# A change to a kernel

A Trainium2 kernel in Tile for eight cores. Each change is traced through the code before it is run; then its result is given, and at the end why.

## The inputs

From the reference program:

~~~python
kernel_name = 'mk_adj_resnorm_d4_adj_r2_d69749'
~~~

The reference program's inputs, by name, type and shape, before any split over the cores:

~~~text
x: bfloat16 [16, 512, 128]
adj: bfloat16 [16, 512, 512]
L0_gnn_eps: bfloat16 [1]
L0_gnn_W1: bfloat16 [128, 256]
L0_gnn_b1: bfloat16 [256]
L0_gnn_W2: bfloat16 [256, 128]
L0_gnn_b2: bfloat16 [128]
L1_gnn_w_se: bfloat16 [3, 128]
L1_gnn_b_se: bfloat16 [3]
L1_gnn_conv1_w: bfloat16 [128, 128, 1]
L1_gnn_bn1_g: bfloat16 [128]
L1_gnn_bn1_b: bfloat16 [128]
L1_gnn_bn1_m: bfloat16 [128]
L1_gnn_bn1_v: bfloat16 [128]
L1_gnn_conv2_w: bfloat16 [128, 128, 17]
L1_gnn_bn2_g: bfloat16 [128]
L1_gnn_bn2_b: bfloat16 [128]
L1_gnn_bn2_m: bfloat16 [128]
L1_gnn_bn2_v: bfloat16 [128]
L1_gnn_w_msg: bfloat16 [128, 128]
L1_gnn_b_msg: bfloat16 [128]
L1_gnn_w_ih: bfloat16 [384, 256]
L1_gnn_b_ih: bfloat16 [384]
L1_gnn_w_hh: bfloat16 [384, 128]
L1_gnn_b_hh: bfloat16 [384]
L2_gnn_W: bfloat16 [128, 128]
L2_gnn_a1: bfloat16 [128]
L2_gnn_a2: bfloat16 [128]
L2_gnn_g1: bfloat16 [512]
L2_gnn_b1: bfloat16 [512]
L2_gnn_g2: bfloat16 [512]
L2_gnn_b2: bfloat16 [512]
L2_gnn_g3: bfloat16 [128]
L2_gnn_b3: bfloat16 [128]
L3_gnn_W_w: bfloat16 [128, 128]
L3_gnn_W_b: bfloat16 [128]
L3_gnn_a_w: bfloat16 [256]
L3_gnn_a_b: bfloat16 [1]
~~~

## The kernel

This version passes the check below. Parts that the changes do not touch are left out, as marked.

~~~python
from contextlib import ExitStack
from concourse import mybir
from concourse.libnrt import get_dma_mask_from_physical
from concourse.replica_groups import PhysicalAddress, logical_to_physical_core_id
ALU = mybir.AluOpType
ACT = mybir.ActivationFunctionType
AX = mybir.AxisListType
BF = mybir.dt.bfloat16
F32 = mybir.dt.float32
LNEXP = "natural_log_exp_and_others"
GROUP = [list(range(8))]
def input_shard_spec():
    cores = ("core_a", "core_b", "hbm")
    return {"x": (cores, None, None), "adj": (cores, None, None)}
def kernel(tc, ins, outs):
    nc = tc.nc
    ins = {k: v[:] for k, v in ins.items()}
    x, adj = ins["x"], ins["adj"]
    out = outs[0][:]
    B, N, D, T = 2, 512, 128, 4
    SPLIT = 256
    with ExitStack() as stack, tc.sbuf_pool(name="const", bufs=1) as cp, tc.sbuf_pool(name="work", bufs=1) as wp, \
         tc.sbuf_pool(name="tmp", bufs=2) as tp, tc.sbuf_pool(name="tmq", bufs=3) as tq, tc.psum_pool(name="ps", bufs=8) as pp:
        def ps(name):
            return pp.tile([128, 512], F32, name=name, tag="ps")
        def mm(o, l, r, start, stop):
            nc.tensor.matmul(o, lhsT=l, rhs=r, start=start, stop=stop)
# ... lines 28 to 32 left out
        identf = cp.tile([128, 128], F32, name="identf")
# ... lines 34 to 36 left out
        rowsA = cp.tile([32, 128], BF, name="rowsA")
        rowsB = cp.tile([32, 128], BF, name="rowsB")
        onesd = cp.tile([128, 128], BF, name="onesd")
        nc.vector.memset(onesd[:], 1.0 / 128)
        ones = cp.tile([128, 512], BF, name="ones")
        nc.vector.memset(ones[:], 1.0)
        eps5 = cp.tile([128, 1], F32, name="eps5")
# ... lines 44 to 46 left out
        mhalf = cp.tile([128, 4], F32, name="mhalf")
        nc.vector.memset(mhalf[:], -0.5)
        ident = cp.tile([128, 128], BF, name="ident")
        nc.vector.tensor_copy(out=ident[:], in_=identf[:])
        nident = cp.tile([128, 128], BF, name="nident")
        nc.vector.tensor_scalar(out=nident[:], in0=identf[:], scalar1=-1.0, scalar2=None, op0=ALU.mult)
        Cm = cp.tile([128, 128], BF, name="Cm")
        nc.vector.tensor_scalar(out=Cm[:], in0=identf[:], scalar1=-1.0 / 128, scalar2=None, op0=ALU.add)
        hCm = cp.tile([128, 128], BF, name="hCm")
        nc.vector.tensor_scalar(out=hCm[:], in0=Cm[:], scalar1=0.5, scalar2=None, op0=ALU.mult)
        nhCm = cp.tile([128, 128], BF, name="nhCm")
        nc.vector.tensor_scalar(out=nhCm[:], in0=Cm[:], scalar1=-0.5, scalar2=None, op0=ALU.mult)
        hident = cp.tile([128, 128], BF, name="hident")
        nc.vector.tensor_scalar(out=hident[:], in0=identf[:], scalar1=0.5, scalar2=None, op0=ALU.mult)
        rows0 = cp.tile([3, 128], BF, name="rows0")
        W2 = cp.tile([128, 2, 128], BF, name="W2")
        nc.scalar.dma_start(out=W2[:], in_=ins["L0_gnn_W2"].rearrange("(k p) o -> p k o", p=128))
        xT = cp.tile([128, B, N], BF, name="xT")
        nc.sync.dma_start_transpose(out=xT[:].rearrange("p b n -> p (b n)").unsqueeze(1),
                                    in_=x.rearrange("b n d -> (b n) d"))
        adjT = cp.tile([128, B, T, N], BF, name="adjT")
        for h in range(2):
            nc.sync.dma_start_transpose(out=adjT[:, 0, 2 * h:2 * h + 2], in_=adj[0, :, h * 256:(h + 1) * 256])
        W1 = cp.tile([128, 256], BF, name="W1")
        nc.sync.dma_start(out=W1[:], in_=ins["L0_gnn_W1"])
        nc.sync.dma_start_transpose(out=adjT[:, 1], in_=adj[1])
        conv2n = cp.tile([128, 128, 17], BF, name="conv2n")
        nc.sync.dma_start(out=conv2n[:], in_=ins["L1_gnn_conv2_w"])
        epsc = cp.tile([128, 1], BF, name="epsc")
        colA, colB = {}, {}
        def load_rows(tile, idx, names, eng):
            k = 0
            for nm in names:
                v = ins[nm]
                n = v.shape[0] // 128
                eng.dma_start(out=tile[k:k + n, :], in_=v.rearrange("(t p) -> t p", p=128))
                idx[nm] = k
                k += n
            return k
        nc.gpsimd.dma_start(out=epsc[:], in_=ins["L0_gnn_eps"].unsqueeze(0).broadcast_to([128, 1]))
        load_rows(rows0, {}, ["L0_gnn_b1", "L0_gnn_b2"], nc.gpsimd)
        rows1 = cp.tile([4, 128], BF, name="rows1")
# ... lines 89 to 91 left out
        conv1T = cp.tile([128, 1, 128], BF, name="conv1T")
        nc.sync.dma_start_transpose(out=conv1T[:], in_=ins["L1_gnn_conv1_w"].rearrange("o c k -> o (c k)"))
        wmsgT = cp.tile([128, 1, 128], BF, name="wmsgT")
        nc.sync.dma_start_transpose(out=wmsgT[:], in_=ins["L1_gnn_w_msg"])
        wihT = cp.tile([128, 2, 384], BF, name="wihT")
        nc.sync.dma_start_transpose(out=wihT[:], in_=ins["L1_gnn_w_ih"])
        whhT = cp.tile([128, 1, 384], BF, name="whhT")
        nc.sync.dma_start_transpose(out=whhT[:], in_=ins["L1_gnn_w_hh"])
        wse3 = cp.tile([3, 128], BF, name="wse3")
        nc.scalar.dma_start(out=wse3[:], in_=ins["L1_gnn_w_se"])
        bmsg = cp.tile([128, 128], BF, name="bmsg")
        nc.scalar.dma_start(out=bmsg[:], in_=ins["L1_gnn_b_msg"].unsqueeze(0).broadcast_to([128, 128]))
        W2g = cp.tile([128, 128], BF, name="W2g")
        nc.sync.dma_start(out=W2g[:], in_=ins["L2_gnn_W"])
        W3 = cp.tile([128, 128], BF, name="W3")
# ... lines 107 to 109 left out
        W = 266
        h1 = wp.tile([128, B, 3 * W], BF, name="h1")
        nc.vector.memset(h1[:], 0.0)
        ws = cp.tile([128, 96], BF, name="ws")
        nc.vector.memset(ws[:], 0.0)
        mulL, mulR, bL, bR = [cp.tile([96, 1], F32, name=n) for n in ("mulL", "mulR", "bL", "bR")]
# ... lines 116 to 118 left out
        recv1 = cp.tile([128, 8, 16], F32, name="recv1")
        recv2 = cp.tile([128, B, 8, 24], F32, name="recv2")
        recv3 = cp.tile([128, 8, 12], F32, name="recv3")
        allout = cp.tile([128, B, 2, 8, 256], BF, name="allout")
        cc = stack.enter_context(tc.collective(
            replica_groups=GROUP, shared_outs=[recv1[:], recv2[:], recv3[:], allout[:]], sems=8))
        incs = {}
        def exchange(k, dst, src, wait=True):
            inc = incs[k] = cc.remote_dma_broadcast_einops(dst, src, remote_sem=cc.sems[k], repeat="R p f -> S p R f")
            if wait:
                cc.wait_inc(cc.sems[k], inc, acquire=[dst])
# ... lines 130 to 145 left out
        def dep(later, earlier):
            tc.add_manual_dep(later.ins, earlier.ins.name,
                              mybir.DependencyInfo(mybir.DependencyClass.NoSync, mybir.DependencyReason.DATA),
                              reason="table order")
        def layernorm_sq(yc, u, bias=None, n=512):
            sq = tp.tile([128, 512], BF, name=f"sq{u}", tag="lnsq")
            nc.scalar.activation(sq[:, 0:n], yc[:, 0:n], ACT.Square, **({} if bias is None else dict(bias=bias)))
            return yc, sq
        def layernorm_end(st, dst, u, bias=None, after=None, n=512, defer=False):
# ... lines 155 to 157 left out
            lv = tp.tile([128, 512], F32, name=f"lv{u}", tag="lnlv")
# ... lines 159 to 161 left out
            rs = tp.tile([128, 512], F32, name=f"rs{u}", tag="lnrs")
            def tail():
                last_exp.append(nc.scalar.activation(rs[:, 0:n], lv[:, 0:n], ACT.Exp, scale=-0.5))
            def mult():
                if bias is None:
                    nc.vector.tensor_tensor(out=dst, in0=yc[:, 0:n], in1=rs[:, 0:n], op=ALU.mult)
                else:
                    nc.vector.scalar_tensor_tensor(out=dst, in0=yc[:, 0:n], scalar=bias, in1=rs[:, 0:n], op0=ALU.add,
                                                   op1=ALU.mult)
# ... lines 171 to 174 left out
        def layernorm_pool(st, dst, u, n):
# ... lines 176 to 178 left out
            ys = tp.tile([128, 512], F32, name=f"ys{u}", tag="lnlv")
            vv = tp.tile([128, 4], F32, name=f"vv{u}", tag="vv")
            rs = tp.tile([128, 4], F32, name=f"rp{u}", tag="rp")
            hi = tp.tile([128, 4], BF, name=f"rh{u}", tag="rh")
            lo = tp.tile([128, 4], BF, name=f"rl{u}", tag="rlo")
# ... lines 184 to 187 left out
            def copy():
                nc.scalar.activation(ys[:, 0:n], yc[:, 0:n], ACT.Copy)
            def split():
                nc.vector.tensor_copy(out=hi[:, 0:k], in_=rs[:, 0:k])
                nc.vector.tensor_tensor(out=lo[:, 0:k], in0=rs[:, 0:k], in1=hi[:, 0:k], op=ALU.subtract)
            def finish():
                bc = ps(f"bc{u}")
                def mms():
                    for i in range(k):
                        o = bc[:, i * 128:(i + 1) * 128]
                        mm(o, hi[:, i:i + 1].broadcast_to([128, 128]), ident[:], True, False)
                        mm(o, lo[:, i:i + 1].broadcast_to([128, 128]), ident[:], False, True)
                def mul():
                    nc.vector.tensor_tensor(out=dst, in0=ys[:, 0:n], in1=bc[:, 0:n], op=ALU.mult)
                return mms, mul
            return copy, split, finish
        def warm(n, rhs=None):
            p = ps("warm")
            for _ in range(n):
                mm(p[:], ones[:, 0:128], ones[:] if rhs is None else rhs, True, True)
        x1 = wp.tile([128, B, N], BF, name="x1")
        xn = cp.tile([128, B, T, D], BF, name="xn")
        x2 = wp.tile([128, B, N], BF, name="x2")
        c0 = cp.tile([128, 3], F32, name="c0")
        b2b = cp.tile([128, 1], BF, name="b2b")
        b2c = cp.tile([128, 1], F32, name="b2c")
        eps1 = cp.tile([128, 1], F32, name="eps1")
        w2s = cp.tile([128, 2], F32, name="w2s")
        W2c = cp.tile([128, 2, 128], BF, name="W2c")
        conv2T = cp.tile([128, 17, 128], BF, name="conv2T")
        conv2S = cp.tile([128, 8, 128], BF, name="conv2S")
        cA = cp.tile([128, 32], F32, name="cA")
        def A(nm, i=0):
            return cA[:, colA[nm] + i:colA[nm] + i + 1]
        gb = cp.tile([128, 2], F32, name="gb")
        pool_order.close()
        ej = cp.tile([128, B, T], F32, name="ej")
        Wh = wp.tile([128, B, T, 128], BF, name="Wh")
        eib = wp.tile([128, B, N], BF, name="eib")
        pay1 = cp.tile([128, B, 2, T], F32, name="pay1")
        st = cp.tile([128, B, 2, 6], F32, name="st")
        ag = cp.tile([128, B, 2], F32, name="ag")
        sqa = cp.tile([128, B, T], F32, name="sqa")
        pst, pj = {}, {}
        def ei_part(i, b, lo, hi):
            pst[i] = ps(f"pst{i}")
            if b not in pj:
                pj[b] = ps(f"pj{b}")
            mm(pst[i][:, lo:hi], WgT[:, 256:384], x2[:, b, lo:hi], True, True)
            for t in range(lo // 128, hi // 128):
                mm(pj[b][:, t:t + 1], x2[:, b, t * 128:(t + 1) * 128], WgT[:, 128:129], True, True)
        def ei_stats(i, b, lo, hi):
            nc.vector.bn_stats(out=st[:, b, i % 2], in_=pst[i][:, lo:hi])
        def gather_ej(b, n):
            nc.vector.tensor_copy(out=ej[:, b], in_=pj[b][:, 0:T])
            nc.vector.bn_aggr(out=ag[:, b], in_=st[:, b, 0:n].rearrange("p a k -> p (a k)"))
        def moments():
            mean, var = [ag[:, :, k:k + 1].broadcast_to([128, B, T]) for k in range(2)]
            nc.vector.tensor_tensor(out=pay1[:, :, 0], in0=ej[:], in1=mean, op=ALU.add)
            nc.vector.tensor_tensor(out=sqa[:], in0=pay1[:, :, 0], in1=pay1[:, :, 0], op=ALU.mult)
            nc.vector.tensor_tensor(out=pay1[:, :, 1], in0=sqa[:], in1=var, op=ALU.add)
        def wh_mm(b):
            pwh[b] = ps(f"wh{b}")
            for t in range(T):
                mm(pwh[b][:, t * 128:(t + 1) * 128], x2[:, b, t * 128:(t + 1) * 128], WgT[:, 0:128], True, True)
        def wh_out(b):
            nc.scalar.activation(Wh[:, b].rearrange("p t o -> p (t o)"), pwh[b][:], ACT.Copy)
        def ei_out(b, src):
            nc.scalar.activation(eib[:, b], src[:], ACT.Copy)
        pwh = {}
        yc0, ycC, hT = {}, {}, {}
        def xnat(b):
            px = ps(f"pxn{b}")
            for t in range(T):
                mm(px[:, t * 128:(t + 1) * 128], xT[:, b, t * 128:(t + 1) * 128], ident[:], True, True)
            o = xn[:, b].rearrange("p t d -> p (t d)")
            if b == 0:
                nc.vector.tensor_copy(out=o, in_=px[:])
            else:
                nc.scalar.activation(o, px[:], ACT.Copy)
        H2 = (slice(0, 256), slice(256, 512))
        def l0_agg(b, t0, t1):
            if t0 == 0:
                agp[b] = ps(f"ag{b}")
            for t in range(t0, t1):
                mm(agp[b][:], xn[:, b, t], adjT[:, b, t], t == 0, t == T - 1)
        def l0_mix(b, sl):
            nc.vector.scalar_tensor_tensor(out=hT[b][:, sl], in0=xT[:, b, sl], scalar=eps1[:, 0:1], in1=agp[b][:, sl],
                                           op0=ALU.mult, op1=ALU.add)
        agp, hd, hps, half = {}, {}, {}, {}
        for b in range(B):
            hT[b] = cp.tile([128, 512], BF, name=f"hT{b}")
            for k in range(2):
                hd[b, k] = cp.tile([128, 512], BF, name=f"hd{b}{k}")
        def l0_hid(b, sl, u=""):
            n = sl.stop - sl.start
            for k in range(2):
                p = hps[b, k, u] = ps(f"hp{b}{k}{u}")
                mm(p[:, 0:n], W1[:, k * 128:(k + 1) * 128], hT[b][:, sl], True, True)
        def l0_act(b, sl, u=""):
            n = sl.stop - sl.start
            nc.scalar.activation(hd[b, 0][:, sl], hps[b, 0, u][:, 0:n], ACT.Relu, bias=c0[:, 0:1])
            nc.vector.tensor_scalar(out=hd[b, 1][:, sl], in0=hps[b, 1, u][:, 0:n], scalar1=c0[:, 1:2], scalar2=0.0,
                                    op0=ALU.add, op1=ALU.max)
        def l0_in(b, sl, u=""):
            yc0[b, u] = ps(f"yc0{b}{u}")
            mm(yc0[b, u][:, 0:sl.stop - sl.start], Cm[:], xT[:, b, sl], True, False)
        def l0_out(b, sl, u=""):
            for k in range(2):
                mm(yc0[b, u][:, 0:sl.stop - sl.start], W2c[:, k], hd[b, k][:, sl], False, k == 1)
        c2p = {}
        def conv_sum(j):
            pairs = conv2T[:, 2 * j:2 * j + 8].rearrange("p (j two) o -> p two j o", two=2)
            nc.gpsimd.tensor_tensor(out=conv2S[:, j:j + 4], in0=pairs[:, 0], in1=pairs[:, 1], op=ALU.add)
        def conv_w(g):
            n = min(4, 17 - g)
            p = c2p[g] = ps(f"c2p{g}")
            for k in range(n):
                mm(p[:, k * 128:(k + 1) * 128], conv2n[:, :, g + k], ident[:], True, True)
        def conv_out(g):
            n = min(4, 17 - g)
            o, i = conv2T[:, g:g + n].rearrange("p k o -> p (k o)"), c2p[g][:, 0:n * 128]
            if g != 4:
                nc.vector.tensor_copy(out=o, in_=i)
            else:
                nc.scalar.activation(o, i, ACT.Copy)
        def bn_fold(pre, cols, eng, v):
            s = cp.tile([128, 1], F32, name=pre + "s")
            c = cp.tile([128, 1], F32, name=pre + "c")
            def ln():
                nc.scalar.activation(s[:], v, ACT.Ln, bias=eps5[:, 0:1])
            def exp():
                last_exp.append(nc.scalar.activation(s[:], s[:], ACT.Exp, scale=-0.5))
            def fold():
                g, m, b = cols()
                eng.tensor_tensor(out=s[:], in0=s[:], in1=g, op=ALU.mult)
                eng.tensor_tensor(out=c[:], in0=s[:], in1=m, op=ALU.mult)
                eng.tensor_tensor(out=c[:], in0=b, in1=c[:], op=ALU.subtract)
            return s, c, ln, exp, fold
        with tc.manual_schedule(engines={mybir.EngineType.PE}):
# ... lines 328 to 356 left out
            cA1 = cp.tile([128, 4], F32, name="cA1")
# ... lines 358 to 391 left out
            def head_conv(b):
                p = ps(f"c1{b}")
                mm(p[:], conv1T[:, 0], x1[:, b], True, True)
                o = h1[:, b, 4:4 + 2 * (W + 1)].rearrange("p (two w) -> p two w", two=2)[:, :, 0:N // 2]
                nc.scalar.activation(o, p[:].rearrange("p (i two) -> p two i", two=2), ACT.Relu, scale=s1bn[:, 0:1],
                                     bias=c1bn[:, 0:1])
                e = W - 1
                nc.gpsimd.tensor_tensor(out=h1[:, b, 2 * W + 1:2 * W + e], in0=h1[:, b, 1:e], in1=h1[:, b, W + 1:W + e],
                                        op=ALU.add)
            def head_se(b):
                pL = ps(f"pL{b}")
                pR = ps(f"pR{b}")
                hLR[b] = pL, pR
                mm(pL[0:96], ws[:], x1[:, b], True, True)
                mm(pR[0:96], ws[:], x1[:, b], True, True)
            def head_out(b):
                pL, pR = hLR[b]
                sL = tq.tile([96, 512], BF, name=f"sL{b}", tag="sL", bufs=2)
                sR = tq.tile([96, 512], BF, name=f"sR{b}", tag="sR", bufs=2)
                nc.vector.tensor_scalar(out=sR[:], in0=pR[0:96], scalar1=mulR[:, 0:1], scalar2=bR[:, 0:1], op0=ALU.mult,
                                        op1=ALU.add)
                nc.scalar.activation(sL[:], pL[0:96], ACT.Identity, scale=mulL[:, 0:1], bias=bL[:, 0:1])
                sLR[b] = (sL, sR)
            def head_sq(b):
                sL, sR = sLR[b]
                nc.vector.tensor_tensor(out=sR[32:35], in0=sR[32:35], in1=sR[32:35], op=ALU.mult)
                nc.vector.tensor_tensor(out=sL[64:67], in0=sL[64:67], in1=sL[64:67], op=ALU.mult)
            def messages(b):
                pm = ps(f"pm{b}")
                for t in range(T):
                    mm(pm[:, t * 128:(t + 1) * 128], x1[:, b, t * 128:(t + 1) * 128], wmsgT[:, 0], True, True)
                msg[b] = tq.tile([128, T, 128], BF, name=f"msg{b}", tag="msg")
                nc.vector.tensor_tensor(out=msg[b][:], in0=pm[:].rearrange("p (t o) -> p t o", t=T),
                                        in1=bmsg[:].unsqueeze(1).broadcast_to([128, T, 128]), op=ALU.add)
                nc.vector.tensor_scalar(out=msg[b][:], in0=msg[b][:], scalar1=0.0, scalar2=None, op0=ALU.max)
            late = []
            def near(b, t, late_mult=False):
# ... lines 429 to 431 left out
                ex = tq.tile([128, 512], BF, name=f"ex{b}{t}", tag="ex")
                nc.scalar.activation(ex[:], pd[:], ACT.Exp)
                am[b, t] = tq.tile([128, 512], BF, name=f"am{b}{t}", tag="am", bufs=6)
                eng = nc.gpsimd if (b, t) in ((0, 2), (1, 2)) else nc.vector
                def mult():
                    eng.tensor_tensor(out=am[b, t][:], in0=ex[:], in1=adjT[:, b, t], op=ALU.mult)
# ... lines 438 to 441 left out
            def aggr(b, t):
                if t == 0:
                    pn[b] = ps(f"pn{b}")
                mm(pn[b][:], msg[b][:, t], am[b, t][:], t == 0, t == T - 1)
                if t == T - 1:
                    xnm[b] = tq.tile([128, 512], BF, name=f"xnm{b}", tag="xnm")
                    nc.scalar.activation(xnm[b][:], pn[b][:], ACT.Copy)
            taps = [p + j for p, j in zip("AABBAABBAAAAABBBBCCCCCCCCC", "01012323456784567012345678")]
            uu = {}
            def conv(c, k0, k1):
                b, lo, hi = c
                w = (hi - lo) // 2
                for f, j in taps[k0:k1]:
                    j = int(j)
                    if j == 0:
                        pc[c, f] = ps(f"pc{f}{b}{lo}")
                    k = "ABC".index(f)
                    n, first = (w + 1, 0) if f == "A" else (w, 1)
                    tap = (conv2T[:, 2 * j], conv2T[:, min(2 * j + 1, 16)], conv2S[:, j] if j < 8 else conv2T[:, 16])[k]
                    at = k * W + lo // 2 + first + j
                    mm(pc[c, f][:, 0:n], tap, h1[:, b, at:at + n], j == 0, j == (7 if f == "B" else 8))
            def halves(ap):
                return ap.rearrange("p (i two) -> p two i", two=2)
            def conv_a(c):
                b, lo, hi = c
                w = (hi - lo) // 2
                uu[c] = tq.tile([128, 2, 256], F32, name=f"uu{b}{lo}", tag="uu", bufs=2)
                xs = halves(x1[:, b, lo:hi])
                for k, sc in enumerate((s2bn, ns2bn)):
                    if c == c0_:
                        nc.scalar.activation(uu[c][:, k, 0:w], pc[c, "A"][:, k:k + w], ACT.Copy, scale=sc[:, 0:1])
                    else:
                        nc.vector.scalar_tensor_tensor(out=uu[c][:, k, 0:w], in0=pc[c, "A"][:, k:k + w], scalar=sc[:, 0:1],
                                                       in1=xs[:, k], op0=ALU.mult, op1=ALU.add)
                if c == c0_:
                    nc.gpsimd.tensor_tensor(out=uu[c][:, :, 0:w], in0=uu[c][:, :, 0:w], in1=xs, op=ALU.add)
            def conv_b(c):
                b, lo, hi = c
                w = (hi - lo) // 2
                xcv[c] = tq.tile([128, 512], BF, name=f"xcv{b}{lo}", tag="xcv")
                for k, (sc, o) in enumerate(((s2bn, halves(xcv[c][:, 0:hi - lo])[:, 0]), (ns2bn, uu[c][:, 1, 0:w]))):
                    nc.vector.scalar_tensor_tensor(out=o, in0=pc[c, "B"][:, 0:w], scalar=sc[:, 0:1], in1=uu[c][:, k, 0:w],
                                                   op0=ALU.mult, op1=ALU.add)
            def conv_c(c):
                b, lo, hi = c
                w = (hi - lo) // 2
                o = xcv[c][:, 0:hi - lo]
                nc.vector.scalar_tensor_tensor(out=halves(o)[:, 1], in0=pc[c, "C"][:, 0:w], scalar=s2bn[:, 0:1],
                                               in1=uu[c][:, 1, 0:w], op0=ALU.mult, op1=ALU.add)
                nc.vector.tensor_scalar(out=o, in0=o, scalar1=c2bn[:, 0:1], scalar2=0.0, op0=ALU.add, op1=ALU.max)
            def gru_x(c):
                b, lo, hi = c
                n = hi - lo
                pgate[c] = [ps(f"pg{b}{lo}{g}") for g in range(4)]
                for g in range(3):
                    mm(pgate[c][g][:, 0:n], whhT[:, 0, g * 128:(g + 1) * 128], x1[:, b, lo:hi], True, g == 2)
                hn[c] = tq.tile([128, 512], BF, name=f"hn{b}{lo}", tag="hn")
                nc.scalar.activation(hn[c][:, 0:n], pgate[c][2][:, 0:n], ACT.Identity, bias=A("L1_gnn_b_hh", 2))
                for g, w in ((0, 0), (1, 1), (3, 2)):
                    mm(pgate[c][g][:, 0:n], wihT[:, 1, w * 128:(w + 1) * 128], xnm[b][:, lo:hi], g == 3, False)
            def gru_c(c):
                b, lo, hi = c
                n = hi - lo
                for g, w in ((0, 0), (1, 1), (3, 2)):
                    mm(pgate[c][g][:, 0:n], wihT[:, 0, w * 128:(w + 1) * 128], xcv[c][:, 0:n], False, g < 2)
                gate[c] = []
                for g in range(2):
                    tg = tq.tile([128, 512], BF, name=f"tg{b}{lo}{g}", tag=f"tg{g}")
                    i = nc.scalar.activation(tg[:, 0:n], pgate[c][g][:, 0:n], ACT.Tanh, scale=0.5, bias=gb[:, g:g + 1])
                    dep(i, tanh_set)
                    tanhs.append(i)
                    gate[c].append(tg)
                ru = tq.tile([128, 512], BF, name=f"ru{b}{lo}", tag="ru")
# ... lines 515 to 517 left out
            def gru_n(c):
                b, lo, hi = c
                n = hi - lo
                mm(pgate[c][3][:, 0:n], hident[:], gate[c][2][:, 0:n], False, True)
                nn_[c] = tq.tile([128, 512], BF, name=f"nn{b}{lo}", tag="nn")
                i = nc.scalar.activation(nn_[c][:, 0:n], pgate[c][3][:, 0:n], ACT.Tanh, bias=A("L1_gnn_b_ih", 2))
                dep(i, tanh_set)
                tanhs.append(i)
            def gru_z(c):
                b, lo, hi = c
                n = hi - lo
                zx = tq.tile([128, 512], BF, name=f"zx{b}{lo}", tag="ss")
                nc.vector.scalar_tensor_tensor(out=zx[:, 0:n], in0=gate[c][1][:, 0:n], scalar=3.0, in1=x1[:, b, lo:hi],
                                               op0=ALU.add, op1=ALU.mult)
                ss[c] = zx
            def gru_e(c):
                b, lo, hi = c
                n = hi - lo
                ee = tq.tile([128, 512], BF, name=f"ee{b}{lo}", tag="ee")
# ... lines 537 to 541 left out
                ss[c] = tq.tile([128, 512], BF, name=f"ss{b}{lo}", tag="ss")
                nc.gpsimd.tensor_tensor(out=ss[c][:, 0:n], in0=x1[:, b, lo:hi], in1=nn_[c][:, 0:n], op=ALU.add)
                dd = tq.tile([128, 512], BF, name=f"dd{b}{lo}", tag="dd", bufs=1)
                nc.vector.tensor_tensor(out=dd[:, 0:n], in0=x1[:, b, lo:hi], in1=nn_[c][:, 0:n], op=ALU.subtract)
                nc.vector.scalar_tensor_tensor(out=ee[:, 0:n], in0=gate[c][1][:, 0:n], scalar=1.0, in1=dd[:, 0:n],
                                               op0=ALU.add, op1=ALU.mult)
            def gru_o(c):
                b, lo, hi = c
                n = hi - lo
                yc = yc1[c] = ps(f"yc1{b}{lo}")
                mm(yc[:, 0:n], (Cm if c == c0_ else hCm)[:], ss[c][:, 0:n], True, False)
                if c == c2_:
                    return
                mm(yc[:, 0:n], (hCm if c == c0_ else nhCm)[:], gate[c][3][:, 0:n], False, True)
                return layernorm_sq(yc, f"1{b}{lo}", n=n)
            cB = cp.tile([128, 32], F32, name="cB")
            cBb = cp.tile([128, 32], BF, name="cBb")
            WgT = cp.tile([128, 384], BF, name="WgT")
            wbcB = cp.tile([128, 128], F32, name="wbcB")
            W3T = cp.tile([128, 129], BF, name="W3T")
            def Bc(nm, i=0, n=1):
                return cB[:, colB[nm] + i:colB[nm] + i + n]
            def Bb(nm, i=0):
                return cBb[:, colB[nm] + i:colB[nm] + i + 1]
            def l2w_a():
                pB = ps("pB")
                mm(pB[:, 0:32], rowsB[:, :], ident[0:32, 0:32], True, True)
                nc.vector.tensor_copy(out=cB[:], in_=pB[:, 0:32])
                nc.vector.tensor_copy(out=cBb[:], in_=cB[:])
            pwg = []
            def l2w_b():
                pWg = ps("pWg")
                mm(pWg[:, 0:128], W2g[:], ident[:], True, True)
                mm(pWg[:, 128:129], W2g[:], Bb("L2_gnn_a2"), True, True)
                mm(pWg[:, 256:384], W2g[:], Bb("L2_gnn_a1").broadcast_to([128, 128]), True, True)
                pwg.append(pWg)
            def l2w_out():
                nc.vector.tensor_copy(out=WgT[:, 0:129], in_=pwg[0][:, 0:129])
                nc.vector.tensor_copy(out=WgT[:, 256:384], in_=pwg[0][:, 256:384])
            def l2w_c():
                pW3 = ps("pW3")
                mm(pW3[:, 0:128], W3[:], Cm[:], True, True)
                mm(pW3[:, 128:129], W3[:], Bb("L3_gnn_a_w", 1), True, True)
                mm(pW3[:, 256:384], Bb("L3_gnn_W_b").broadcast_to([128, 128]), Cm[:], True, True)
                nc.vector.tensor_copy(out=wbcB[:], in_=pW3[:, 256:384])
                nc.vector.tensor_copy(out=W3T[:], in_=pW3[:, 0:129])
# ... lines 588 to 594 left out
            for i in range(2):
                nc.gpsimd.tensor_tensor(out=gb[:, i:i + 1], in0=A("L1_gnn_b_ih", i), in1=A("L1_gnn_b_hh", i), op=ALU.add)
            nc.gpsimd.tensor_scalar(out=gb[:], in0=gb[:], scalar1=0.5, scalar2=None, op0=ALU.mult)
            conv_w(8)
            conv(c0_, 0, 8)
# ... lines 600 to 612 left out
            conv(c0_, 8, 16)
            s2bn, c2bn, bn_ln, bn_exp, bn_mix = bn_fold("bn2", lambda: [A(f"L1_gnn_bn2_{k}") for k in "gmb"], nc.gpsimd,
                                                        A("L1_gnn_bn2_v"))
            ns2bn = cp.tile([128, 1], F32, name="ns2bn")
            bn_ln()
            bn_exp()
            bn_mix()
            nc.gpsimd.tensor_scalar(out=ns2bn[:], in0=s2bn[:], scalar1=-1.0, scalar2=None, op0=ALU.mult)
            head_conv(1)
            head_se(1)
# ... lines 623 to 697 left out
            for e in tanhs:
                dep(ln_set, e)
            mm(yl[:, 0:n2], nhCm[:], gate[c2_][3][:, 0:n2], False, True)
            p1a()
            ycs = tp.tile([128, n2], BF, name="ycs", tag="ycs", bufs=1)
            nc.vector.tensor_copy(out=ycs[:], in_=yl[:, 0:n2])
            sql = tp.tile([128, 512], BF, name="sq12", tag="lnsq")
# ... lines 705 to 717 left out
            lvl = tp.tile([128, 512], F32, name="lv12", tag="lnlv")
            rsl = tp.tile([128, 512], F32, name="rs12", tag="lnrs")
            dep(nc.scalar.activation(lvl[:, 0:n2 + k2], vl[:, 0:n2 + k2], ACT.Ln, bias=eps5[:, 0:1]), ln_set)
            nc.scalar.activation(rsl[:, 0:n2 + k2], lvl[:, 0:n2 + k2], ACT.Exp, scale=-0.5)
            p1b_mul()
            gather_ej(0, 1)
# ... lines 724 to 727 left out
            eil = tp.tile([128, n2], F32, name="eil", tag="eil", bufs=1)
# ... lines 729 to 741 left out
        sm = lambda name, n=T: cp.tile([128, n], F32, name=name)
        bb = lambda ap: ap.unsqueeze(1).broadcast_to([128, B, T])
        b1v = Bc("L2_gnn_b1", 0, T)
        S1 = cp.tile([128, 2, T], F32, name="S1")
        dj = cp.tile([128, B, T], F32, name="dj")
        c1 = cp.tile([128, B, T], F32, name="c1")
        c1q = cp.tile([128, B, T], F32, name="c1q")
        var1, l1, r1, s1, s1q, b1q, g2q = [sm(n) for n in ("var1", "l1", "r1", "s1", "s1q", "b1q", "g2q")]
        nc.vector.tensor_scalar(out=b1q[:], in0=b1v, scalar1=0.25, scalar2=None, op0=ALU.mult)
        nc.vector.tensor_scalar(out=g2q[:], in0=Bc("L2_gnn_g2", 0, T), scalar1=0.8, scalar2=None, op0=ALU.mult)
        nc.vector.reduce_sum(out=S1[:].rearrange("p k t -> p (k t)"),
                             in_=recv1[:].rearrange("p r (b k) -> p k (r b)", b=2), axis=AX.X)
        nc.vector.scalar_tensor_tensor(out=var1[:], in0=S1[:, 0], scalar=-1.0 / 16, in1=S1[:, 0], op0=ALU.mult, op1=ALU.mult)
        nc.vector.scalar_tensor_tensor(out=dj[:], in0=bb(S1[:, 0]), scalar=-1.0 / 16, in1=ej[:], op0=ALU.mult, op1=ALU.add)
        nc.vector.tensor_tensor(out=var1[:], in0=var1[:], in1=S1[:, 1], op=ALU.add)
        nc.vector.tensor_scalar(out=var1[:], in0=var1[:], scalar1=0.0, scalar2=None, op0=ALU.max)
        nc.scalar.activation(l1[:], var1[:], ACT.Ln, scale=1.0 / 16, bias=eps5[:, 0:1])
        nc.scalar.activation(r1[:], l1[:], ACT.Exp, scale=-0.5)
        nc.vector.tensor_tensor(out=dj[:], in0=dj[:], in1=bb(Bc("L2_gnn_g1", 0, T)), op=ALU.mult)
        nc.vector.tensor_tensor(out=c1[:], in0=dj[:], in1=bb(r1[:]), op=ALU.mult)
        nc.vector.tensor_tensor(out=s1[:], in0=r1[:], in1=Bc("L2_gnn_g1", 0, T), op=ALU.mult)
        nc.vector.tensor_tensor(out=c1[:], in0=c1[:], in1=bb(b1v), op=ALU.add)
        y01 = tp.tile([128, 512], BF, name="y01", tag="mn")
        nc.vector.tensor_scalar(out=y01[:], in0=eib[:, 0], scalar1=s1[:, 1:2], scalar2=c1[:, 0, 1:2], op0=ALU.mult,
                                op1=ALU.add)
        nc.vector.tensor_scalar(out=s1q[:], in0=s1[:], scalar1=0.25, scalar2=None, op0=ALU.mult)
        nc.vector.tensor_scalar(out=c1q[:], in0=c1[:], scalar1=0.25, scalar2=None, op0=ALU.mult)
        R = wp.tile([128, B, T, N], BF, name="R")
        L = wp.tile([128, B, T, N], BF, name="L")
        Y = wp.tile([128, B, T, N], BF, name="Y")
        pay2 = cp.tile([128, B, T, 6], F32, name="pay2")
# ... lines 773 to 776 left out
        def quarter(b, t, eng):
            eng.tensor_scalar(out=Y[:, b, t], in0=eib[:, b], scalar1=s1q[:, t:t + 1], scalar2=c1q[:, b, t:t + 1],
                                    op0=ALU.mult, op1=ALU.add)
        def leaky(b, t, eng):
            eng.tensor_tensor(out=L[:, b, t], in0=R[:, b, t], in1=Y[:, b, t], op=ALU.add)
        for b, t in tiles[:1] + tiles[2:]:
            nc.scalar.activation(R[:, b, t], eips[b][:], ACT.Relu, scale=s1[:, t:t + 1], bias=c1[:, b, t:t + 1])
        nc.vector.tensor_scalar(out=R[:, 0, 1], in0=y01[:], scalar1=0.0, scalar2=None, op0=ALU.max)
        quarter(0, 1, nc.gpsimd)
        for b, t in tiles[1:2] + tiles[:1] + tiles[2:]:
            nc.vector.bn_stats(out=pay2[:, b, t], in_=R[:, b, t])
            if (b, t) == (1, 1):
                wh_mm(1)
        for b, t in tiles[4:]:
            nc.scalar.activation(Y[:, b, t], eips[b][:], ACT.Identity, scale=s1q[:, t:t + 1], bias=c1q[:, b, t:t + 1])
        leaky(0, 1, nc.gpsimd)
        quarter(0, 0, nc.gpsimd)
        leaky(0, 0, nc.gpsimd)
        exchange(7, recv2[:, 0], pay2[:, 0].rearrange("p t k -> p (t k)"), wait=False)
        quarter(0, 2, nc.gpsimd)
        exchange(1, recv2[:, 1], pay2[:, 1].rearrange("p t k -> p (t k)"))
        cc.wait_inc(cc.sems[7], incs[7], acquire=[recv2[:, 0]])
# ... lines 799 to 801 left out
        quarter(0, 3, nc.vector)
        leaky(0, 2, nc.gpsimd)
        leaky(0, 3, nc.gpsimd)
        leaky(1, 0, nc.gpsimd)
        leaky(1, 1, nc.vector)
        ag2 = cp.tile([128, T, 2], F32, name="ag2")
# ... lines 808 to 816 left out
        nc.vector.scalar_tensor_tensor(out=t3[:], in0=t1[:], scalar=0.5, in1=t3[:], op0=ALU.mult, op1=ALU.add)
        nc.scalar.activation(l2[:], t3[:], ACT.Ln, scale=0.64, bias=eps5[:, 0:1])
        nc.scalar.activation(r2[:], l2[:], ACT.Exp, scale=-0.5)
        leaky(1, 2, nc.vector)
        leaky(1, 3, nc.vector)
        nc.vector.tensor_tensor(out=c2[:], in0=mL[:], in1=r2[:], op=ALU.mult)
        nc.vector.tensor_tensor(out=s2[:], in0=r2[:], in1=g2q[:], op=ALU.mult)
        nc.vector.tensor_tensor(out=c2[:], in0=Bc("L2_gnn_b2", 0, T), in1=c2[:], op=ALU.subtract)
        att = Y
        pay3 = cp.tile([128, 2, 6], F32, name="pay3")
        def scaled(b, t, eng):
            if eng is nc.scalar:
                nc.scalar.activation(att[:, b, t], L[:, b, t], ACT.Identity, scale=s2[:, t:t + 1], bias=c2[:, t:t + 1])
            else:
                eng.tensor_scalar(out=att[:, b, t], in0=L[:, b, t], scalar1=s2[:, t:t + 1], scalar2=c2[:, t:t + 1],
                                  op0=ALU.mult, op1=ALU.add)
        scaled(0, 2, nc.scalar)
        scaled(1, 1, nc.scalar)
        scaled(1, 2, nc.scalar)
        scaled(0, 3, nc.gpsimd)
        scaled(1, 3, nc.gpsimd)
        scaled(1, 0, nc.gpsimd)
        scaled(0, 0, nc.vector)
        scaled(0, 1, nc.vector)
        mxs, mxt = {}, {}
        full = slice(0, 512)
        for b in range(B):
            mxt[b] = tp.tile([128, 2, 512], BF, name=f"mx{b}", tag="mx")
            mxs[b] = tp.tile([128, 512], BF, name=f"mxx{b}", tag="mxx")
        def tree_pair(b, k, t0, t1, sl=full):
            nc.vector.tensor_tensor(out=mxt[b][:, k, sl], in0=att[:, b, t0, sl], in1=att[:, b, t1, sl], op=ALU.max)
        def tree_top(b, sl=full):
            nc.vector.tensor_tensor(out=mxs[b][:, sl], in0=mxt[b][:, 0, sl], in1=mxt[b][:, 1, sl], op=ALU.max)
# ... lines 850 to 862 left out
        def top(b, h):
            if b == 0:
                pts[h] = ps(f"pt{h}")
            for t in range(2):
                o = (2 * h + t) * 128
                mm(pts[h][:, (2 * b + t) * 128:(2 * b + t + 1) * 128], mxs[b][:, o:o + 128], ident[:], True, True)
        def top_end(b, h):
            mcols[b, h] = tp.tile([128, 2], BF, name=f"mcol{b}{h}", tag=f"mcol{h}")
            nc.vector.reduce_max(out=mcols[b, h][:], in_=pts[h][:, b * 256:(b + 1) * 256].rearrange("p (t j) -> p t j", t=2), axis=AX.X)
        def mcol(b, u):
            return mcols[b, u // 2][:, u % 2:u % 2 + 1].broadcast_to([128, 128])
        hp3 = [wp.tile([128, 512], BF, name=f"hpr{b}") for b in range(B)]
        E, EA, pnum, pden, mcols = {}, {}, {}, {}, {}
        pas = {}
        def lifted(b, t):
            pas[b, t] = ps(f"pa{b}{t}")
            mm(pas[b, t][:], ident[:], att[:, b, t], True, False)
        def lowered(b, t):
            E[b, t] = tp.tile([128, 512], BF, name=f"E{b}{t}", tag="E", bufs=8)
            pa = pas[b, t]
            for u in range(T):
                mm(pa[:, u * 128:(u + 1) * 128], mcol(b, u), nident[:], False, u == T - 1)
            nc.scalar.activation(E[b, t][:], pa[:], ACT.Exp)
        def masked(b, t, eng=nc.vector):
            EA[b, t] = tp.tile([128, 512], BF, name=f"EA{b}{t}", tag="EA", bufs=8)
            eng.tensor_tensor(out=EA[b, t][:], in0=E[b, t][:], in1=adjT[:, b, t], op=ALU.mult)
        def den(b, src, first, last):
            if first:
                pden[b] = ps(f"pden{b}")
            mm(pden[b][:], ones[:, 0:128], src[:], first, last)
        def pair(b, t, eng):
            es = tp.tile([128, 512], BF, name=f"es{b}{t}", tag=f"es{t}", bufs=2 - t // 2)
            eng.tensor_tensor(out=es[:], in0=E[b, t][:], in1=E[b, t + 1][:], op=ALU.add)
            return es
        def num(b, t):
            if t == 0:
                pnum[b] = ps(f"pnum{b}")
            mm(pnum[b][:], Wh[:, b, t], EA[b, t][:], t == 0, t == T - 1)
        lds, rds = {}, {}
        def recip(b):
            lds[b] = tp.tile([128, 512], F32, name=f"ld{b}", tag="lnlv")
            rds[b] = tp.tile([128, 512], F32, name=f"rd{b}", tag="lnrs")
            for sl in H2:
                nc.scalar.activation(lds[b][:, sl], pden[b][:, sl], ACT.Ln)
            for sl in H2:
                nc.scalar.activation(rds[b][:, sl], lds[b][:, sl], ACT.Exp, scale=-1.0)
        def ratio(b, h):
            sl = H2[h]
            nc.vector.tensor_tensor(out=hp3[b][:, sl], in0=pnum[b][:, sl], in1=rds[b][:, sl], op=ALU.mult)
        def ratio_stats(b):
            nc.vector.bn_stats(out=pay3[:, b], in_=hp3[b][:])
        dve_order = ExitStack()
        dve_order.enter_context(tc.manual_schedule(engines={mybir.EngineType.DVE, mybir.EngineType.Activation}))
# ... lines 916 to 941 left out
        lifted(1, 3)
        es0 = pair(0, 0, nc.gpsimd)
        masked(0, 1)
        masked(0, 3, nc.gpsimd)
        lowered(1, 0)
        lowered(1, 1)
# ... lines 948 to 952 left out
        num(0, 1)
        den(0, es0, True, False)
        den(0, et0, False, True)
        masked(1, 0)
        es1 = pair(1, 0, nc.gpsimd)
        masked(1, 1)
        num(0, 2)
        num(0, 3)
        masked(1, 2)
        recip(0)
        masked(1, 3)
        den(1, E[1, 2], True, False)
        den(1, E[1, 3], False, False)
        num(1, 0)
        den(1, es1, False, True)
        num(1, 1)
        num(1, 2)
        num(1, 3)
        recip(1)
        ratio(0, 0)
        ratio(0, 1)
        ratio_stats(0)
        ratio(1, 0)
        ratio(1, 1)
        ratio_stats(1)
        yc2 = {}
        for b, k in ((0, "A"), (0, "B"), (1, "B"), (1, "A")):
            if (b, k) == (1, "B"):
                pwarm = ps("pwarm")
                pc3 = ps("pc3")
            yc2[b, k] = ps(f"yc2{b}{k}")
            mm(yc2[b, k][:], Cm[:], x2[:, b], True, False)
        for _ in range(14):
            mm(pwarm[:], ones[:, 0:128], E[1, 3][:], True, True)
        exchange(2, recv3[:], pay3[:].rearrange("p s k -> p (s k)"))
        ag3 = sm("ag3", 2)
        nc.vector.bn_aggr(out=ag3[:], in_=recv3[:].rearrange("p r k -> p (r k)"))
        l3, r3, s3, c3, c3n, mg3, ng3 = [sm(n, 1) for n in ("l3", "r3", "s3", "c3", "c3n", "mg3", "ng3")]
        c3b = cp.tile([128, 1], BF, name="c3b")
        c3c = cp.tile([128, 1], F32, name="c3c")
        nc.scalar.activation(l3[:], ag3[:, 1:2], ACT.Ln, bias=eps5[:, 0:1])
        nc.scalar.activation(r3[:], l3[:], ACT.Exp, scale=-0.5)
        nc.vector.tensor_tensor(out=mg3[:], in0=ag3[:, 0:1], in1=Bc("L2_gnn_g3"), op=ALU.mult)
        nc.vector.tensor_scalar(out=ng3[:], in0=mg3[:], scalar1=-1.0, scalar2=None, op0=ALU.mult)
        nc.vector.tensor_tensor(out=s3[:], in0=r3[:], in1=Bc("L2_gnn_g3"), op=ALU.mult)
        nc.vector.scalar_tensor_tensor(out=c3n[:], in0=mg3[:], scalar=r3[:, 0:1], in1=Bc("L2_gnn_b3"), op0=ALU.mult,
                                       op1=ALU.subtract)
        nc.vector.scalar_tensor_tensor(out=c3[:], in0=ng3[:], scalar=r3[:, 0:1], in1=Bc("L2_gnn_b3"), op0=ALU.mult,
                                       op1=ALU.add)
        ycb = wp.tile([128, B, N], BF, name="ycb")
        en, rl, sqs = {}, {}, {}
        def elu_neg(b):
            mn = tp.tile([128, 512], BF, name=f"mn{b}", tag="mn")
            nc.vector.tensor_scalar(out=mn[:], in0=hp3[b][:], scalar1=s3[:, 0:1], scalar2=c3n[:, 0:1], op0=ALU.mult,
                                    op1=ALU.min)
            if b == 0:
                nc.vector.tensor_scalar(out=c3b[:], in0=c3n[:], scalar1=-1.0, scalar2=None, op0=ALU.mult)
            en[b] = tp.tile([128, 512], BF, name=f"en{b}", tag="en")
            nc.scalar.activation(en[b][:], mn[:], ACT.Exp, bias=c3[:, 0:1])
        def elu_pos(b):
            rl[b] = tp.tile([128, 512], BF, name=f"rl{b}", tag="rl")
            nc.vector.tensor_scalar(out=rl[b][:], in0=hp3[b][:], scalar1=s3[:, 0:1], scalar2=c3n[:, 0:1], op0=ALU.mult,
                                    op1=ALU.max)
        def shift():
            mm(pc3[:, 0:1], Cm[:], c3b[:, 0:1], True, True)
            nc.vector.tensor_copy(out=c3c[:], in_=pc3[:, 0:1])
        def centre(b, src, stop, ks="BA"):
            for k in ks:
                mm(yc2[b, k][:], Cm[:], src[b][:], False, stop)
        def square(b):
            sqs[b] = tp.tile([128, 512], BF, name=f"sq2{b}", tag="lnsq")
            nc.scalar.activation(sqs[b][:], yc2[b, "B"][:], ACT.Square, bias=c3c[:, 0:1])
        def natural(ap):
            return [ap[:, t * 128:(t + 1) * 128] for t in range(T)]
        def strided(ap):
            v = ap.rearrange("d (p t) -> d t p", t=T)
            return [v[:, t] for t in range(T)]
        ph, pf, px, lv2, rs2, fl, gl, hg, xb = ({} for _ in range(9))
        def variance(b):
            pf[b] = ps(f"p3f{b}")
            for t, blk in enumerate(natural(sqs[b])):
                mm(pf[b][:, 8 + t:9 + t], blk, onesd[:, 0:1], True, True)
            for t, blk in enumerate(strided(sqs[b][:])):
                mm(pf[b][:, 12 + t:13 + t], blk, onesd[:, 0:1], True, True)
            lv2[b] = tp.tile([128, 8], F32, name=f"lv2{b}", tag="lv2")
            rs2[b] = tp.tile([128, 8], F32, name=f"rs2{b}", tag="rs2")
        def rstd(b):
            nc.scalar.activation(lv2[b][:], pf[b][:, 8:16], ACT.Ln, bias=eps5[:, 0:1])
            nc.scalar.activation(rs2[b][:], lv2[b][:], ACT.Exp, scale=-0.5)
        def project_f(b):
            for t, blk in enumerate(natural(ycb[:, b])):
                mm(pc3[:, 4 + 4 * b + t:5 + 4 * b + t], blk, W3T[:, 128:129], True, True)
        def project(b):
            ph[b] = [ps(f"p3h{b}{i}") for i in range(2)]
            px[b] = ps(f"p3x{b}")
            for t, blk in enumerate(natural(ycb[:, b])):
                mm(ph[b][t // 2][:, (t % 2) * 128:(t % 2) * 128 + 128], blk, W3T[:, 0:128], True, True)
            for t, blk in enumerate(strided(ycb[:, b])):
                mm(px[b][:, t * 128:(t + 1) * 128], blk, Cm[:], True, True)
            fl[b] = tp.tile([128, T], F32, name=f"f{b}", tag="f")
            gl[b] = tp.tile([128, T], F32, name=f"g{b}", tag="g")
            hg[b] = tp.tile([128, T, 129], BF, name=f"hg{b}", tag="hg")
            xb[b] = tp.tile([128, T, 128], F32, name=f"xb{b}", tag="xb")
        def logits(b):
            nc.vector.tensor_tensor(out=fl[b][:], in0=pc3[:, 4 + 4 * b:8 + 4 * b], in1=rs2[b][:, 0:T], op=ALU.mult)
        def weights(b):
            nc.scalar.activation(gl[b][:], fl[b][:], ACT.Exp)
            nc.scalar.activation(hg[b][:, :, 128], fl[b][:], ACT.Exp)
        def factors(b):
            nc.vector.tensor_tensor(out=fl[b][:], in0=gl[b][:], in1=rs2[b][:, 0:T], op=ALU.mult)
        def values(b):
            value_half(b, 0)
            value_col(b, 2)
            value_col(b, 3)
        def value_half(b, i):
            nc.vector.tensor_tensor(out=hg[b][:, 2 * i:2 * i + 2, 0:128],
                                    in0=ph[b][i][:, 0:256].rearrange("p (t o) -> p t o", t=2),
                                    in1=fl[b][:, 2 * i:2 * i + 2].unsqueeze(2).broadcast_to([128, 2, 128]), op=ALU.mult)
        def value_col(b, t):
            nc.scalar.activation(hg[b][:, t, 0:128], ph[b][t // 2][:, (t % 2) * 128:(t % 2) * 128 + 128], ACT.Copy,
                                 scale=fl[b][:, t:t + 1])
        def skip(b, t):
            nc.vector.scalar_tensor_tensor(out=xb[b][:, t], in0=px[b][:, t * 128:(t + 1) * 128],
                                           scalar=rs2[b][:, T + t:T + t + 1], in1=wbcB[:], op0=ALU.mult, op1=ALU.add)
        pq, yv, sqv, vs, lv3, rden, ob = ({} for _ in range(7))
        for b in range(B):
            yv[b] = tp.tile([128, T, 128], F32, name=f"yv{b}", tag="yv")
            sqv[b] = tp.tile([128, T, 128], BF, name=f"sqv{b}", tag="sqv")
            vs[b] = tp.tile([128, T], F32, name=f"vs{b}", tag="vs")
            lv3[b] = tp.tile([128, T], F32, name=f"lv3{b}", tag="lv3")
            rden[b] = tp.tile([128, T], F32, name=f"rden{b}", tag="rden")
        def attend(b, h):
            av = adjT[:, b].rearrange("m k (p t) -> m k t p", t=T)
            pq[b, h] = ps(f"pq{b}{h}")
            for t in range(2):
                for k in range(T):
                    mm(pq[b, h][:, t * 256:t * 256 + 129], av[:, k, 2 * h + t], hg[b][:, k], k == 0, k == T - 1)
        def whole(b, h):
            nc.vector.reciprocal(out=rden[b][:, 2 * h:2 * h + 2], in_=pq[b, h][:].rearrange("p (t o) -> p t o", t=2)[:, :, 128])
        def combine_y(b, h):
            pv = pq[b, h][:].rearrange("p (t o) -> p t o", t=2)
            for t in (2 * h, 2 * h + 1):
                nc.vector.scalar_tensor_tensor(out=yv[b][:, t], in0=pv[:, t % 2, 0:128], scalar=rden[b][:, t:t + 1],
                                               in1=xb[b][:, t], op0=ALU.mult, op1=ALU.add)
        def combine_s(b, h):
            for t in (2 * h, 2 * h + 1):
                nc.scalar.activation(sqv[b][:, t], yv[b][:, t], ACT.Square, accum_out=vs[b][:, t:t + 1])
        def combine(b, h):
            combine_y(b, h)
            combine_s(b, h)
        def scale(b, h):
            hs = slice(2 * h, 2 * h + 2)
            nc.scalar.activation(lv3[b][:, hs], vs[b][:, hs], ACT.Ln, scale=1.0 / 128, bias=eps5[:, 0:1])
            nc.scalar.activation(lv3[b][:, hs], lv3[b][:, hs], ACT.Exp, scale=-0.5)
        def send(b, h):
            hs = slice(2 * h, 2 * h + 2)
            ob[b, h] = allout[:, b, h, 0]
            nc.vector.tensor_tensor(out=ob[b, h].rearrange("p (t o) -> p t o", t=2), in0=yv[b][:, hs],
                                    in1=lv3[b][:, hs].unsqueeze(2).broadcast_to([128, 2, 128]), op=ALU.mult)
        def store(k, src):
            b, h = (k - 3) // 2, (k - 3) % 2
            nc.sync.dma_start(out=out.rearrange("(r b) (p h t) d -> b h p r (t d)", b=B, h=2, t=2)[b, h], in_=src)
        elu_neg(0)
        elu_pos(0)
        elu_neg(1)
        elu_pos(1)
        shift()
        centre(0, rl, False)
        centre(0, en, True)
        square(0)
        nc.vector.tensor_scalar(out=ycb[:, 0], in0=yc2[0, "A"][:], scalar1=c3c[:, 0:1], scalar2=None, op0=ALU.add)
        centre(1, rl, False, "A")
        centre(1, en, True, "A")
        nc.vector.tensor_scalar(out=ycb[:, 1], in0=yc2[1, "A"][:], scalar1=c3c[:, 0:1], scalar2=None, op0=ALU.add)
        variance(0)
        project_f(0)
        centre(1, rl, False, "B")
        centre(1, en, True, "B")
        project(0)
        rstd(0)
        logits(0)
        weights(0)
        square(1)
        factors(0)
        values(0)
# ... lines 1138 to 1156 left out
        combine_y(0, 1)
        scale(0, 0)
        value_col(1, 3)
        send(0, 0)
        combine_s(0, 1)
        warm(3, en[1][:])
        attend(1, 0)
        attend(1, 1)
        scale(0, 1)
        skip(1, 0)
        skip(1, 1)
        whole(1, 0)
        combine_y(1, 0)
        combine_s(1, 0)
        scale(1, 0)
        send(0, 1)
        skip(1, 2)
# ... lines 1174 to 1177 left out
        send(1, 0)
        scale(1, 1)
        send(1, 1)
        ship_to_rank0([(3 + 2 * b + h, allout[:, b, h], ob[b, h])
# ... lines 1182 to 1185 left out
~~~

## The check

Each version is built for the chip and then run in the instruction-level simulator with its race detector on. The run must end, and the outputs must be finite and agree with the reference within bounds. A version can fail by a data race, a semaphore race, a deadlock, NaN or inf, wrong values, a read of memory that it has not written, or a refusal by the build. The simulator fills memory that was never written with NaN and refuses most reads of bytes that still belong to an earlier tile. Tile gives a tile its slot at its first write; tiles of one tag take their slots in the order in which the code first writes them, while other ready work may be reordered; a deadlock over slots is found when the kernel is built.

## Change 1, to the kernel above

~~~diff
--- before.py
+++ after.py
@@ -963,8 +963,8 @@
         masked(1, 3)
         den(1, E[1, 2], True, False)
         den(1, E[1, 3], False, False)
+        den(1, es1, False, True)
         num(1, 0)
-        den(1, es1, False, True)
         num(1, 1)
         num(1, 2)
         num(1, 3)
@@ -990,8 +990,7 @@
         l3, r3, s3, c3, c3n, mg3, ng3 = [sm(n, 1) for n in ("l3", "r3", "s3", "c3", "c3n", "mg3", "ng3")]
         c3b = cp.tile([128, 1], BF, name="c3b")
         c3c = cp.tile([128, 1], F32, name="c3c")
-        nc.scalar.activation(l3[:], ag3[:, 1:2], ACT.Ln, bias=eps5[:, 0:1])
-        nc.scalar.activation(r3[:], l3[:], ACT.Exp, scale=-0.5)
+        nc.gpsimd.tensor_scalar(out=r3[:], in0=ag3[:, 1:2], scalar1=1e-5, scalar2=-0.5, op0=ALU.add, op1=ALU.pow)
         nc.vector.tensor_tensor(out=mg3[:], in0=ag3[:, 0:1], in1=Bc("L2_gnn_g3"), op=ALU.mult)
         nc.vector.tensor_scalar(out=ng3[:], in0=mg3[:], scalar1=-1.0, scalar2=None, op0=ALU.mult)
         nc.vector.tensor_tensor(out=s3[:], in0=r3[:], in1=Bc("L2_gnn_g3"), op=ALU.mult)
~~~

### Trace

1. Hunk by hunk.
   - Hunk 1 moves `den(1, es1, False, True)` ahead of `num(1, 0)`. It touches `pden[1]` and `pnum[1]` (tag "ps", 8 slots, one 2 KiB bank each) and reads `es1` and `ones`.
   - Hunk 2 removes the ACT Ln into `l3` and the ACT Exp into `r3`. It adds one GpSimd `tensor_scalar` from `ag3[:, 1:2]` into `r3`, both [128, 1] F32 in SBUF. The tile `l3` loses its only writer and reader.

2. Accumulation in `pden[1]`. The order for b=1 is `den(1, E[1, 2], True, False)`, `den(1, E[1, 3], False, False)`, then `den(1, es1, False, True)`. Start flags are True, False, False and stop flags are False, False, True, both before and after. `num(1, 0)` was merely issued between the second and third. Does the other group's start flag interfere? `num(1, 0)` has start `t == 0` in `pnum[1]`, a different tile of one full bank. The Trainium skill on PSUM says a `first_mm` clears only the bank holding its output, so neither group touches the other's bits. The sum remains E[1,2]+E[1,3]+(E[1,0]+E[1,1]).

3. Is `es1` written before the moved read? `es1 = pair(1, 0, nc.gpsimd)` stands after `masked(1, 0)`, well above. It adds `E[1, 0]` and `E[1, 1]`, written by `lowered(1, 0)` and `lowered(1, 1)`, printed earlier still. The tile comes under tag "es0" with bufs = 2 - 0 = 2: `es0` and `es1` take one slot each. Tile tracks the read after write, so the matmul waits for GpSimd.

4. Can PE waiting earlier on GpSimd form a cycle? Suppose PE runs exactly in code order. `den(1, es1)` waits on GpSimd's add, which waits on ACT's Exp into `E[1, 0]` and `E[1, 1]`, which wait on PE matmuls of `lowered(1, 0)` and `lowered(1, 1)`, all issued earlier. On GpSimd the printed work just ahead is `pair(0, 0)` and `masked(0, 3)`, which need `E[0, *]`. None of these needs `num(1, 0)`. The first-write order under tag "ps" is the same too: `pden[1]` is first written at its E[1,2] matmul, `pnum[1]` at `num(1, 0)`, and the moved call takes no slot. `recip(1)`, the reader of `pden[1]`, comes after both positions. No cycle arises.

5. Arithmetic of the new line: r3 = (ag3 variance + 1e-5)^(-0.5). The old pair was exp(-0.5·ln(var + eps5)). The memset of `eps5` is in omitted lines, though its name and its use as layer-norm epsilon agree with 1e-5. `ag3[:, 1:2]` is the variance from `bn_aggr`, the same column as before. A variance is not negative, so the base is at least about 1e-5 and the power is finite, at most about 316.

6. Operand legality. In and out are F32 SBUF; the PSUM prohibition for GpSimd does not apply. The scalars are fp32 immediates. Is `ALU.pow` accepted on this engine? The Trainium skill does not say. The printed `mhalf`, a [128, 4] tile of -0.5, next to `vv` and `rp` in `layernorm_pool`, hints at an existing power with exponent -0.5, but its reading line is left out. This stays an open risk, with no printed line showing a refusal.

7. Ordering around `r3`. Write: GpSimd. Reads: `s3` (in0), `c3n` and `c3` (scalar `r3[:, 0:1]`), all on DVE. Formerly ACT wrote it, so the DVE reads were already cross-engine; Tile emits their waits by tile history. `ag3` is written by DVE `bn_aggr`, and GpSimd now waits on that. The printed manual order names DVE and Activation. Could GpSimd hoist the op above `exchange(2, ...)`? It depends on `ag3`, hence on `recv3` and the wait for sems[2], so it cannot be ready earlier.

8. Removed ACT work. Gone are the wait of Ln on `ag3`, of Exp on `l3`, and of DVE on ACT for `r3`. The next printed ACT instruction, the Exp in `elu_neg(0)`, waits on `mn` and `c3`, which still follow `r3`. Neither removed instruction was passed to `dep` or appended to `last_exp`. `recip` before and `rstd` after use Ln and Exp as well, so the table need is unchanged.

9. `l3` is still allocated by `sm` but never touched. With slots given at first write, it takes none and nothing reads it.

10. Weighing: no race, cycle, stale read or numeric shift follows from the printed lines. The riskiest new access is the GpSimd write of `r3` with `ALU.pow`; its order is closed by the tracked reads in `s3`, `c3n` and `c3`. A refusal of the opcode is the remaining doubt. The forecast is a pass.

Verdict before the run: it passes the check (chance of passing: 80 in 100).

### Result

The version was refused by the build.

~~~text
AssertionError: tensor_scalar on nc.gpsimd: op0=add and op1=pow must each be one of bypass, add, subtract, mult, max, min, is_equal, is_gt, is_ge, is_le, is_lt, the Pool engine's TENSOR_SCALAR op set (neuron-cc: NCC_IXCG966 "Instruction engine check failed (Pool)"; a bit-vector op pair is a Vector-engine-only form there, NCC_IBIR766). not_equal and the bit-vector ops run on nc.vector.tensor_scalar; divide, pow, mod and abs_max on neither engine's tensor_scalar
~~~

## Trying a fix

Step 6 of the trace left this open as a risk. The message refuses the added `nc.gpsimd.tensor_scalar` into `r3`: its `op0=add` is in the Pool set, its `op1=pow` is not. The message also bars `pow` from `nc.vector.tensor_scalar`, so another engine cannot save the form. The repair can supply the power by another instruction off ACT.

~~~diff
--- before.py
+++ after.py
@@ -991,5 +991,6 @@
         c3b = cp.tile([128, 1], BF, name="c3b")
         c3c = cp.tile([128, 1], F32, name="c3c")
-        nc.gpsimd.tensor_scalar(out=r3[:], in0=ag3[:, 1:2], scalar1=1e-5, scalar2=-0.5, op0=ALU.add, op1=ALU.pow)
+        nc.gpsimd.tensor_scalar(out=l3[:], in0=ag3[:, 1:2], scalar1=1e-5, scalar2=None, op0=ALU.add)
+        nc.gpsimd.tensor_tensor(out=r3[:], in0=l3[:], in1=mhalf[:, 0:1], op=ALU.pow)
         nc.vector.tensor_tensor(out=mg3[:], in0=ag3[:, 0:1], in1=Bc("L2_gnn_g3"), op=ALU.mult)
         nc.vector.tensor_scalar(out=ng3[:], in0=mg3[:], scalar1=-1.0, scalar2=None, op0=ALU.mult)
~~~

The `tensor_scalar` now holds only `add`, which the message lists, and `tensor_tensor` raises `l3` to the -0.5 that the memset put in `mhalf`. All operands are [128, 1] F32 in SBUF, and `l3` is already allocated. Tile orders both GpSimd writes and the DVE reads of `r3`. The risk is a refusal of `pow` in `tensor_tensor`; `mhalf` likely serves that form in `layernorm_pool`, in left-out lines, so a pass is likelier. Chance of passing: 87 in 100.

The patched version passed the check.

The run confirms that the build takes `ALU.pow` in `nc.gpsimd.tensor_tensor` with `mhalf[:, 0:1]`, and that the outputs agree with the reference. The patched version was not run on a chip. That `mhalf` serves this form in `layernorm_pool` was a guess at left-out lines and stays unproven. The patch cures the fault for the check and keeps both hunks, for one more GpSimd instruction. The moved `den` was not tested alone.

## Why change 1 failed

The deciding rule comes from the message: each of a GpSimd `tensor_scalar`'s two operations must be in the Pool engine's set for that instruction, whatever the data, so one lawful operation does not carry the other. The set belongs to the instruction and not to the engine as a whole. Before the change, the Ln into `l3` and the Exp into `r3` computed the root without any power operation. The moved `den` plays no part.

On a chip. The build refuses this version, so no program exists and nothing reaches a chip.

The trace in hindsight. Step 6 reached the right place and weighed it too lightly. It took `mhalf` as a hint that a power with exponent -0.5 already ran somewhere. But a tile of -0.5 can be an operand of a tensor-with-tensor form, while the added line took its exponent as the immediate `scalar2=-0.5`. The passing run fits that reading: the patched version gives `mhalf[:, 0:1]` to `tensor_tensor`, and the build takes it. At most the hint spoke for that instruction; it said nothing for `tensor_scalar`. That no printed line shows a refusal is no evidence of acceptance; step 10 kept the doubt and still forecast a pass.

The printed code gave no example of `pow` in this instruction. Every printed GpSimd `tensor_scalar` uses only mult or add, and every inverse root that is printed in full goes through `ACT.Ln` and `ACT.Exp` with `scale=-0.5`, even on a [128, 1] tile as in `bn_fold`. That pattern is a reason to look up the operation list but does not show a refusal; the message gives the list.

Steps 2 to 4, on the moved `den`, are in keeping with the passing run of the patched version, which contains the move.

To carry over. When a change moves arithmetic onto GpSimd `tensor_scalar`, check op0 and op1 each against the operation list of that instruction on that engine; `pow` is refused there, and by this message on the Vector form as well, though GpSimd `tensor_tensor` took it here.
